# A change to a kernel

A Trainium2 kernel in raw Bass. Each change is traced through the code before it is run; then its result is given, and at the end why.

## The inputs

From the reference program:

~~~python
kernel_name = 'mk_vit_tower_cls_d1_tok_img256_r4_ca5121'
~~~

The reference program's inputs, by name, type and shape:

~~~text
x: float32 [128, 64, 64, 3]
cls_tok: float32 [1, 1, 64]
L0_tok_fc0_w: float32 [3, 32]
L0_tok_fc0_b: float32 [32]
L0_tok_sw0: float32 [32, 32, 20, 20]
L0_tok_cw0: float32 [32, 32]
L0_tok_cb0: float32 [32]
L0_tok_sw1: float32 [32, 32, 20, 20]
L0_tok_cw1: float32 [32, 32]
L0_tok_cb1: float32 [32]
L0_tok_sw2: float32 [32, 32, 20, 20]
L0_tok_cw2: float32 [32, 32]
L0_tok_cb2: float32 [32]
L0_tok_sw3: float32 [32, 32, 20, 20]
L0_tok_cw3: float32 [32, 32]
L0_tok_cb3: float32 [32]
L0_tok_fc1_w: float32 [32, 64]
L0_tok_fc1_b: float32 [64]
L0_tok_fc2_w: float32 [64, 1]
L0_tok_fc2_b: float32 [1]
L0_attn_in_w: float32 [64, 64]
L0_attn_in_b: float32 [64]
L0_attn_ln_g: float32 [64]
L0_attn_ln_b: float32 [64]
L0_attn_inproj_w: float32 [256, 64]
L0_attn_conv_w: float32 [128, 4]
L0_attn_conv_b: float32 [128]
L0_attn_xproj_w: float32 [48, 128]
L0_attn_dtproj_w: float32 [128, 16]
L0_attn_dtproj_b: float32 [128]
L0_attn_A_log: float32 [128, 16]
L0_attn_Dp: float32 [128]
L0_attn_outproj_w: float32 [64, 128]
L0_attn_out_w: float32 [64, 64]
L0_attn_out_b: float32 [64]
L0_attn_oln_g: float32 [64]
L0_attn_oln_b: float32 [64]
L0_ffn_gate_w: float32 [64, 16]
L0_ffn_gate_b: float32 [16]
L0_ffn_w1: float32 [16, 64, 128]
L0_ffn_b1: float32 [16, 128]
L0_ffn_w2: float32 [16, 128, 64]
L0_ffn_b2: float32 [16, 64]
L0_ffn_gamma: float32 [64]
L0_ffn_beta: float32 [64]
~~~

## The kernel

This version passes the check below. Parts that the changes do not touch are left out, as marked.

~~~python
import numpy as np
from contextlib import ExitStack
import concourse.bass as bass
from concourse import mybir
F32 = mybir.dt.float32
ACT = mybir.ActivationFunctionType
ALU = mybir.AluOpType
P = 128
B, H, W, CH, CIN = 128, 64, 64, 32, 3
M = 20
KR = 2 * M
CHUNK = 16
GI = 4
NG = CHUNK // GI
NCHUNK = B // CHUNK
LAYERS = 4
NB = 8
BC = 512
# ... lines 19 to 60 left out
def fno_program(nc, t, nchunk=NCHUNK):
    ctx = ExitStack()
    with ctx:
        def sb(name, shape):
            return ctx.enter_context(nc.sbuf_tensor(name, shape, F32))
        def sem(name):
            return ctx.enter_context(nc.semaphore(name))
# ... lines 68 to 84 left out
        S = sb("S", [P, 2, KG, CHUNK, HALF])
# ... lines 86 to 94 left out
        ev = [ctx.enter_context(nc.psum_tensor(f"ev{i}", [P, BC], F32)) for i in range(4)]
# ... lines 96 to 194 left out
        def _(sp):
            sp.nop().then_inc(stored, 16)
            def load_coords(chunk, g):
                rows = t["coords"][bass.ds(chunk * NG + g, 1), :, :].rearrange("a p n -> (a p) n")
# ... lines 199 to 208 left out
            with nc.allow_non_contiguous_dma(reason="small weights, once"):
                for dst, src in first_sp:
                    sp.dma_start(dst, src).then_inc(first_in, 16)
                load_coords(0, 1)
                sp.wait_ge(dve_cleared, len(zeroed_dve))
                for dst, src in once:
                    sp.dma_start(dst, src).then_inc(mixw_in, 16)
            sp.wait_ge(cleared, 2 + len(zeroed_pool))
            load_mix(0)
            def chunk_loads(chunk, more, last_coords=None):
# ... lines 219 to 233 left out
                for g in range(NG):
                    sp.wait_ge(rows_ready, chunk * NG + g + 2)
                    rows = t["maps"][bass.ds(chunk * NG + g, 1), :, :].rearrange("a p n -> (a p n)")
                    rows = rows.rearrange("(b a i q n w) -> a n i q b w", b=2, a=2, i=NB, q=4, n=2)
# ... lines 238 to 250 left out
        def _(pe):
            pe.nop().then_inc(g1_used, 1)
            pe.wait_ge(first_in, N_FIRST)
            def run(kind, chunk, ev0, ga0, layer):
# ... lines 255 to 313 left out
                def turn_d(g):
                    for i in range(TURN_D):
                        shared = g == 0 and i % 2
                        ps = ga_tile() if shared else ev_tile()
                        for s in range(4):
# ... lines 319 to 321 left out
                            rows = S[:, r, kg, b0:b0 + 2, :].rearrange("p b k -> p (b k)")
# ... lines 323 to 422 left out
                def last_group(g, v_at, fc2_before):
# ... lines 424 to 462 left out
                    at = n["ev"] + (2 if more else 0)
                    pe.wait_ge(ev_taken, ev0 + at - N_EV + 2)
# ... lines 465 to 521 left out
        def _(dve):
# ... lines 523 to 534 left out
            def run(kind, chunk, ev0, ga0, layer):
# ... lines 536 to 541 left out
                def take(dst, src):
                    dve.tensor_copy(dst, src).then_inc(ev_taken, 1)
# ... lines 544 to 576 left out
                def turn_x(g, part=range(0, TURN_X, 2)):
                    for i in part:
                        if kind != "last":
                            dve.wait_ge(xt_ready, xt_done(kind, chunk, layer) + NB * g + 2 * (i // 2) + 2)
                        take(x_X[:, g, BC * i:BC * i + BC], ev_tile()[:, :])
# ... lines 582 to 590 left out
                def maps(g):
                    dve.tensor_scalar(rows_out[:, g, :], ev_tile()[:, :], fc2_bias[:, :], None, ALU.add)\
# ... lines 593 to 629 left out
        def _(act):
            act.wait_ge(cleared, 2)
            with nc.allow_non_contiguous_dma(reason="small weights, once"):
                for dst, src in first_act:
                    act.dma_start(dst, src).then_inc(first_in, 16)
            act.nop().then_inc(ga_taken, 1)
            def run(kind, chunk, ev0, ga0, layer):
                n = 0
                def inverse_h():
                    m = n
                    for i in range(1, INV_T, 2):
                        act.wait_ge(ga_ready, ga0 + m + 1)
                        act.activation(V[0:HALF + KR, :, 4 * i:4 * i + 4],
                                       ga[m % N_GA][0:HALF + KR, :].rearrange("p (c n) -> p n c", n=P), ACT.Copy)\
# ... lines 644 to 646 left out
                if kind != "first":
                    for kg, k0 in [(1, 0), (1, MIX_K), (KG - 1, 0), (3, 0), (3, MIX_K)]:
# ... lines 649 to 653 left out
                        act.activation(s[:, 1, :, :, 1], z[:, :, :, 0], ACT.Copy, scale=-1.0)
                        act.activation(s[:, 1, :, :, 0], z[:, :, :, 1], ACT.Copy)
                        act.activation(s[:, 0], z, ACT.Copy).then_inc(ga_taken, 1)
                        n += 1
                    for i in range(1, TURN_D, 2):
                        act.wait_ge(ga_ready, ga0 + n + 1)
                        k0 = HALF * (4 * i // (2 * KG)) + J * (4 * i % (2 * KG))
                        act.activation(D[:, :, k0:k0 + 16], ga[n % N_GA][:, :].rearrange("p (k c) -> p c k", c=CH),
                                       ACT.Copy).then_inc(ga_taken, 1)
                        n += 1
                    n = inverse_h()
                for g in range(NG):
                    for i in range(NB):
                        act.wait_ge(ga_ready, ga0 + n - i + 2 * (i // 2) + 2)
                        f = ACT.Copy if kind == "first" else ACT.Gelu
                        bc, h0 = i % 2, 16 * (i // 2)
                        blocks = x_X[:, g, 2 * BC * (i // 2):2 * BC * (i // 2) + 2 * BC]
# ... lines 671 to 677 left out
                    def turn_x(i):
# ... lines 679 to 681 left out
                        act.activation(x_X[:, g, BC * i:BC * i + BC], ga[n % N_GA][:, :], ACT.Copy)\
                            .then_inc(ga_taken, 1)
                        return n + 1
                    def fc1(i):
                        for m in range(J * i, J * i + J):
# ... lines 687 to 691 left out
                            act.activation(g1[:, m % N_G1, :], ga[(n + m - J * i) % N_GA][:, :], ACT.Gelu,
                                           bias=fc1_bias[:, :]).then_inc(ga_taken, 1)
                        return n + J
                    def inverse_h_pair(i):
                        act.wait_ge(ga_ready, ga0 + n + 1)
                        act.activation(V[0:HALF + KR, HALF:P, 8 * i:8 * i + 8],
                                       ga[n % N_GA][0:HALF + KR, :].rearrange("p (c n) -> p n c", n=HALF), ACT.Copy)\
# ... lines 699 to 710 left out
DM, DI, DS, DTR, DC, WS = 64, 128, 16, 16, 4, 32
SEQ = H + 1
BLK = 2048
HB = BLK // 2
# ... lines 715 to 717 left out
NE, FF = 16, 128
# ... lines 719 to 721 left out
def token_program(nc, t):
    ctx = ExitStack()
    with ctx:
        def sb(name, shape, dt=F32):
            return ctx.enter_context(nc.sbuf_tensor(name, shape, dt))
        padded = []
        table = {}
        def sem(name, per_block=0):
            table[name] = (ctx.enter_context(nc.semaphore(name)), per_block)
            return name
        loads = []
        def load(name, shape, src):
            tile = sb(name, shape)
            loads.append((tile, src, tile))
            return tile
        def twice(name, cols, src):
            tile = sb(name, [P, cols])
            for hf in range(2):
                loads.append((tile[DM * hf:DM * hf + DM, :], src, tile))
            return tile
        def diagonal(name, rows, cols, src):
            tile = sb(name, [2 * rows, 2 * cols])
            padded.append(tile[:, :])
            for hf in range(2):
                loads.append((tile[rows * hf:rows * hf + rows, cols * hf:cols * hf + cols], src, tile))
            return tile
        def column(name, n, src):
            return load(name, [n, 1], src.rearrange("(p a) -> p a", a=1))
        def columns(name, src):
            return twice(name, 1, src.rearrange("(p a) -> p a", a=1))
        ident = load("t_ident", [P, P], t["dft"][:, 3 * DFT_N + 2 * P:3 * DFT_N + 3 * P])
        center = diagonal("center", DM, DM, t["center"])
        average = diagonal("average", DM, 1, t["average"][:, 0:1])
        iota = load("iota", [P, NE], t["iota"])
        cls = twice("cls", 1, t["cls"])
        in_w = diagonal("in_wt", DM, DM, t["in_w"])
        in_b = columns("in_b", t["in_b"])
        ln_g, ln_b = columns("ln_g", t["ln_g"]), columns("ln_b", t["ln_b"])
        inproj = twice("inproj", 2 * DI, t["inproj"])
# ... lines 761 to 770 stand in the diff
        Dp = column("Dp", DI, t["Dp"])
        outproj = load("outproj", [DI, DM], t["outproj"])
        out_w = diagonal("out_wt", DM, DM, t["out_w"])
        out_b = columns("out_b", t["out_b"])
        oln_g, oln_b = columns("oln_g", t["oln_g"]), columns("oln_b", t["oln_b"])
        gate_w = diagonal("gate_w", DM, NE, t["gate_w"])
        gate_b = sb("gate_b", [P, NE])
        w1 = twice("w1", NE * FF, t["w1"].rearrange("d e f -> d (e f)"))
        b1 = load("b1", [FF, NE], t["b1"])
# ... lines 780 to 782 left out
        eps, std_first = sb("eps", [P, 1]), sb("std_first", [P, 1])
        sel = sb("sel", [P, 32, P], BF16)
        xdt_t = sb("xdt_t", [DTR, DI])
        draw_w = sb("draw_w", [DI, DI])
        NT = HB // P
        raw = sb("raw", [P, NT, P])
        h0, res, nrm, xn, h1, out_t = [sb(n, [P, HB]) for n in ("h0", "res", "nrm", "xn", "h1", "out_t")]
        last_tok = sb("last_tok", [P, B // 2])
        sq = sb("sq", [P, HB])
        cen = sb("cen", [P, HB])
# ... lines 793 to 800 stand in the diff
        du_t = sb("du_t", [P, 2 * NT, DI])
        b_t = sb("b_t", [P, 2 * NT, DS])
        b_du = [sb(f"b_du{i}", [P, NT, DI]) for i in range(2)]
        hc = [sb(f"hc{i}", [DI, HB]) for i in range(2)]
        yz = sb("yz", [DI, BLK])
        bc_t, bc_sum = sb("bc_t", [P, 2, DS]), sb("bc_sum", [P, 2])
        logits = sb("logits", [P, 2 * NT, NE])
        top_v = sb("top_v", [P, 2 * NT, 8])
        top_i = sb("top_i", [P, 2 * NT, 8], U32)
# ... lines 810 to 813 left out
        gate_p = sb("gate_p", [P, NT, 3, 2 * NE], BF16)
        gate_r = sb("gate_r", [P, NT, 2 * NE])
        ident16 = sb("ident16", [P, P], BF16)
        hid = [sb(f"hid{i}", [FF, 2, BC]) for i in range(2)]
        hid_g = [sb(f"hid_g{i}", [FF, 2, BC]) for i in range(2)]
        psA = ctx.enter_context(nc.psum_tensor("psA", [P, BLK], F32))
        psB = ctx.enter_context(nc.psum_tensor("psB", [P, BLK], F32))
        first_tiles = {id(tile) for tile in (ident, center, average, cls, in_w, in_b, ln_g, ln_b, xproj, dtproj, A)}
        early = [(tile, src) for tile, src, of in loads if id(of) in first_tiles]
        later = [(tile, src) for tile, src, of in loads if id(of) not in first_tiles]
        N_ZERO = 1 + len(decay)
        NS_ALL = 2 * DS
        NC = HB // BC
        NM = NC * NE
        early_in, weights_in = sem("early_in"), sem("weights_in")
        zeroed, padded_ready, sel_ready = sem("zeroed"), sem("padded_ready"), sem("sel_ready")
        ident16_ready = sem("ident16_ready")
# ... lines 831 to 836 left out
        turned = sem("turned", NC)
        raw_free = sem("raw_free", NC)
        h0_ready = sem("h0_ready", NC)
        centered = sem("centered", 5 * NC)
        squared = sem("squared", 5 * NC)
        variance = sem("variance", 5 * NC)
        std_ready = sem("std_ready", 5 * NC)
        rstd_ready = sem("rstd_ready", 5 * NC)
        spread = sem("spread", 5 * NC)
        cen_ready = sem("cen_ready", 5 * NC)
        normed = sem("normed", 4 * NC)
        hin_ready = sem("hin_ready", NC)
        res_ready = sem("res_ready", NC)
        x_ready = sem("x_ready", NC)
        z_ready = sem("z_ready", 1)
        sz_ready = sem("sz_ready", 1)
# ... lines 853 to 864 stand in the diff
        du_turned, du_copied = sem("du_turned", NC), sem("du_copied", NC)
        b_scaled = sem("b_scaled", NS_ALL)
        decay_ready = sem("decay_ready", NS_ALL)
        scanned = sem("scanned", NS_ALL)
        hc_ready = sem("hc_ready", NS_ALL)
        y_added = sem("y_added", NS_ALL)
        yz_ready = sem("yz_ready", 1 + NC)
        proj_ready = sem("proj_ready", 2 * NC)
        hr_ready = sem("hr_ready", 3 * NC)
        gl_ready = sem("gl_ready", 1)
        top_ready = sem("top_ready", 1)
        ge_ready = sem("ge_ready", 1)
        gate_ready = sem("gate_ready", 1)
        gateT_ready, gate_copied = sem("gateT_ready", 1), sem("gate_copied", 1)
        gate_split, splitT_ready = sem("gate_split", 1), sem("splitT_ready", 1)
        hid_ready = sem("hid_ready", NM)
        g_ready = sem("g_ready", NM)
        relu_ready = sem("relu_ready", NM)
        gated = sem("gated", NM)
# ... lines 884 to 890 stand in the diff
                body(blk, BLK, WS)
            body(NBLK, TAIL, 1)
        def stand_alone(eng):
            eng.nop().then_inc(S_(wait_passed), 1)
        def counters(eng, blk):
            seen, before = {}, {}
            def base(per):
                if per not in before:
                    before[per] = blk * per if isinstance(blk, int) else eng.snap(blk * per)
                return before[per]
            def wait(name, k=None, unit=1):
                s, per = table[name]
                k = seen.get(name, 0) + 1 if k is None else k
                seen[name] = k
                eng.wait_ge(s, base(per * unit) + k * unit)
            wait.base = base
            return wait
        def S_(name):
            return table[name][0]
        def cut(w):
            return [(c, min(BC, w - c)) for c in range(0, w, BC)]
        def both(tile, w, c=0, n=None, rows=slice(None)):
            return tile[rows, :].rearrange("p (h n) -> p h n", h=2)[:, :, c:c + (w // 2 if n is None else n)]
        def paired(ps, c, n):
            return ps[:, 2 * c:2 * c + 2 * BC].rearrange("p (h n) -> p h n", h=2)[:, :, 0:n]
        def scans(w):
            return 2 if w == BLK else 1
        def piece(tile, w, s, rows=slice(None)):
            return tile[rows, HB * s:HB * s + HB] if w == BLK else both(tile, w, rows=rows)
# ... lines 920 to 924 left out
        def _(pool):
            for tile in padded:
                pool.memset(tile, 0.0).then_inc(S_(padded_ready), 1)
            pool.memset(eps[:, :], EPS).then_inc(S_(zeroed), 1)
# ... lines 929 to 932 left out
            pool.tensor_copy(ident16[:, :], ident[:, :]).then_inc(S_(ident16_ready), 1)
            pool.wait_ge(S_(ident16_ready), 1)
            for q in range(3):
                if q:
                    pool.wait_ge(S_(sel_ready), q)
                r = slice(32 * q, 32 * q + 32)
# ... lines 939 to 941 left out
        def _(sp):
            sp.nop().then_inc(S_(stored), 16)
            gpb = B // GI // NBLK
            def load_raw(blk):
                src = t["maps"][bass.ds(blk * gpb, gpb), :, :].rearrange("g p n -> (g p n)")
                for hf in range(2):
                    sp.dma_start(raw[:, :, DM * hf:DM * hf + DM],
                                 src.rearrange("(h j n w) -> h n j w", h=2, n=P, w=W)[hf]).then_inc(S_(maps_in), 16)
# ... lines 950 to 955 left out
            sp.wait_ge(S_(padded_ready), len(padded))
            with nc.allow_non_contiguous_dma(reason="small weights, once"):
                for dst, src in later:
                    sp.dma_start(dst[tuple(slice(None) for _ in dst.shape)], src).then_inc(S_(weights_in), 16)
                sp.dma_start(gate_b[:, :], t["gate_b"].rearrange("(a e) -> a e", a=1).to_broadcast([P, NE]))\
                    .then_inc(S_(weights_in), 16)
            with sp.Fori(0, NBLK - 1) as blk:
                sp.wait_ge(S_(raw_free), blk * NC + NC)
# ... lines 964 to 973 left out
        def _(pe):
            pe.wait_ge(S_(early_in), 16 * len(early))
            pe.transpose(psB[0:DTR, 0:DI], xproj[:, 0:DTR], ident[:, :]).then_inc(S_(xdt_turned), 1)
            pe.wait_ge(S_(xdt_ready), 1)
            pe.matmul(psB[:, BC:BC + DI], xdt_t[:, :], dtproj[:, :], start=True, stop=True).then_inc(S_(draw_w_made), 1)
            def body(blk, w, win):
                wait = counters(pe, blk)
                hw = w // 2
                nt, tp = max(hw // P, 1), min(hw, P)
                cuts = cut(hw)
                def packed(ps, lhs, rhs, c, n):
                    return pe.matmul(ps[:, c:c + n], lhs[:, :], rhs[:, c:c + n], start=True, stop=True)
                def layernorm(src, after):
                    for c, n in cuts:
                        wait(after)
                        packed(psA, center, src, c, n).then_inc(S_(centered), 1)
                    for c, n in cuts:
                        wait(squared)
                        for j in range(max(n // P, 1)):
                            last = pe.matmul(psB[0:tp, c + 2 * j:c + 2 * j + 2], sq[:, c + P * j:c + P * j + tp],
                                             average[:, :], start=True, stop=True)
                        last.then_inc(S_(variance), 1)
                    for c, n in cuts:
                        wait(rstd_ready)
                        stand_alone(pe)
                        for j in range(c // P, c // P + max(n // P, 1)):
                            for hf in range(2):
                                last = pe.matmul(psB[DM * hf:DM * hf + DM, HB + P * j:HB + P * j + tp],
                                                 rstd[0:tp, 2 * j + hf:2 * j + hf + 1].to_broadcast([tp, DM]),
                                                 ident[0:tp, 0:tp], start=True, stop=True)
                        last.then_inc(S_(spread), 1)
                if w == BLK:
# ... lines 1006 to 1008 left out
                    for j in range(NT):
                        last = pe.transpose(psA[:, P * j:P * j + P], raw[:, j, :], ident[:, :])
                        if (P * j + P) % BC == 0:
                            last.then_inc(S_(turned), 1)
                layernorm(h0, h0_ready)
                for c, n in cuts:
                    wait(normed)
                    packed(psA, in_w, nrm, c, n).then_inc(S_(hin_ready), 1)
                layernorm(res, res_ready)
                pe.wait_ge(S_(weights_in), 16 * (len(later) + 1))
                for c, n in cuts:
                    wait(normed)
                    stand_alone(pe)
                    for hf in range(2):
                        r = slice(DM * hf, DM * hf + DM)
                        at = 2 * c + BC * hf
                        last = pe.matmul(psA[:, at:at + n], inproj[r, 0:DI], nrm[r, c:c + n], start=True, stop=True)
                    last.then_inc(S_(x_ready), 1)
                for c, n in cuts:
                    for hf in range(2):
                        r = slice(DM * hf, DM * hf + DM)
                        last = pe.matmul(psB[:, HB * hf + c:HB * hf + c + n], inproj[r, DI:2 * DI], nrm[r, c:c + n],
                                         start=True, stop=True)
                last.then_inc(S_(z_ready), 1)
                rows = [(HB * hf + c + P * j, P) for c, n in cuts for hf in range(2) for j in range(BC // P)]
                if w < BLK:
                    rows = [(0, hw), (HB, hw)]
                for k, (c, n) in enumerate(cuts):
                    wait(u_ready)
                    for hf in range(2):
                        at = HB * hf + c
# ... lines 1040 to 1063 stand in the diff
                    m = len(rows) // len(cuts)
                    for j in range(m * k, m * k + m):
                        c, n = rows[j]
# ... lines 1067 to 1073 stand in the diff
                    for hf in range(2):
                        last = pe.matmul(psA[:, hw * hf:hw * hf + hw], bc_sum[0:tp, hf:hf + 1].to_broadcast([tp, DI]),
                                         ident[0:tp, 0:tp], start=True, stop=True)
                    last.then_inc(S_(bc_spread), 1)
                pe.wait_ge(S_(sel_ready), 3)
                ws = min(HB, w)
                slots = [psA[:, HB:2 * HB], psB[:, 0:HB], psB[:, HB:2 * HB]]
                for s in range(scans(w) if win > 1 else 0):
                    def spread_c(n, i):
                        for hf in range(2):
                            which = s if w == BLK else hf
                            at, m = (BC * hf, BC) if w == BLK else (hw * hf, hw)
                            c = BC * hf if w == BLK else 0
                            last = pe.matmul(slots[i % 3][:, at:at + m], sel[0:96, DS * which + n, :], parts[:, c:c + m],
                                             start=True, stop=True)
                        last.then_inc(S_(bc_ready), 1)
                    def turn_b(n, i):
                        wait(b_scaled, DS * s + n + 1)
                        stand_alone(pe)
                        for j in range(ws // P if w == BLK else 2):
                            m = P if w == BLK else hw
# ... lines 1095 to 1097 left out
                    def feed(n, which):
                        i = 2 * (DS * s + n) + which
# ... lines 1100 to 1102 left out
                    def add_y(n):
                        wait(hc_ready, DS * s + n + 1)
                        if s and n == 0:
                            wait(yz_ready, s)
                        for c, m in cut(ws):
                            last = pe.matmul(psA[:, c:c + m], ident[:, :], hc[n % 2][:, c:c + m],
                                             start=n == 0, stop=n == DS - 1)
                        last.then_inc(S_(y_added), 1)
                    for n in range(DS):
# ... lines 1112 to 1115 left out
                    add_y(DS - 1)
                for k, (c, n) in enumerate(cuts):
                    wait(yz_ready, scans(w) + k)
                    stand_alone(pe)
                    for hf in range(2):
                        last = pe.matmul(psB[DM * hf:DM * hf + DM, c:c + n], outproj[:, :],
                                         yz[:, HB * hf + c:HB * hf + c + n], start=True, stop=True)
                    last.then_inc(S_(proj_ready), 1)
                for c, n in cuts:
                    wait(hr_ready)
                    packed(psA, out_w, xn, c, n).then_inc(S_(proj_ready), 1)
                layernorm(xn, hr_ready)
                layernorm(h1, normed)
                for c, n in cuts:
                    wait(normed)
                    for j in range(c // P, c // P + max(n // P, 1)):
                        last = pe.matmul(psA[0:tp, 2 * NE * j:2 * NE * j + 2 * NE], xn[:, P * j:P * j + tp], gate_w[:, :],
                                         start=True, stop=True)
                last.then_inc(S_(gl_ready), 1)
                def first(e, c, n):
                    for hf in range(2):
                        r = slice(DM * hf, DM * hf + DM)
                        at = HB + BC * hf
                        last = pe.matmul(psA[:, at:at + n], w1[r, FF * e:FF * e + FF], xn[r, c:c + n],
                                         start=True, stop=True)
                    last.then_inc(S_(hid_ready), 1)
                def gates(i, e, c, n):
                    for hf in range(2):
                        at = HB * (i % 2) + BC * hf
                        last = pe.matmul(psB[:, at:at + n], sel[0:96, NE * hf + e, :], parts[:, c:c + n],
                                         start=True, stop=True)
                    last.then_inc(S_(g_ready), 1)
                def second(i, e, c, n):
                    wait(gated, i + 1)
                    stand_alone(pe)
                    for hf in range(2):
                        last = pe.matmul(psA[DM * hf:DM * hf + DM, c:c + n], w2[:, e, :], hid_g[i % 2][:, hf, 0:n],
# ... lines 1153 to 1158 left out
                for j in range(nt):
                    last = pe.transpose(psB[0:2 * NE, P * j:P * j + tp],
                                        gate[0:tp, 2 * j:2 * j + 2, :].rearrange("p a e -> p (a e)"), ident[0:tp, 0:tp])
                last.then_inc(S_(gateT_ready), 1)
                wait(gate_split)
                for j in range(nt):
                    last = pe.matmul(psB[0:96, HB + P * j:HB + P * j + tp],
                                     gate_p[0:tp, j, :, :].rearrange("p s a -> p (s a)"), ident16[0:tp, 0:tp],
# ... lines 1167 to 1172 left out
                for c, n in cuts:
                    packed(psA, b2, gate_t, c, n)
                wait(parts_ready)
                for i, (e, c, n) in enumerate(steps):
# ... lines 1177 to 1189 left out
        def _(act):
            act.wait_ge(S_(padded_ready), len(padded))
            with nc.allow_non_contiguous_dma(reason="small weights, once"):
                for dst, src in early:
                    act.dma_start(dst[tuple(slice(None) for _ in dst.shape)], src).then_inc(S_(early_in), 16)
            act.wait_ge(S_(early_in), 16 * len(early))
            act.wait_ge(S_(zeroed), N_ZERO)
            act.activation(A[:, :], A[:, :], ACT.Exp).then_inc(S_(a_ready), 1)
            act.wait_ge(S_(consts_ready), 1)
            def body(blk, w, win):
                wait = counters(act, blk)
                hw = w // 2
                nt, tp = max(hw // P, 1), min(hw, P)
                cuts = cut(hw)
                def sqrt_table():
                    act.activation(std_first[:, :], eps[:, :], ACT.Sqrt)
                def layernorm():
                    for c, n in cuts:
                        wait(centered)
                        act.activation(sq[:, c:c + n], psA[:, c:c + n], ACT.Square).then_inc(S_(squared), 1)
                    for c, n in cuts:
                        j, m = 2 * c // P, 2 * max(n // P, 1)
                        wait(variance)
                        act.activation(std[0:tp, j:j + m], psB[0:tp, c:c + m], ACT.Sqrt, bias=eps[0:tp, :])\
                            .then_inc(S_(std_ready), 1)
                    for c, n in cuts:
                        act.activation(cen[:, c:c + n], psA[:, c:c + n], ACT.Copy).then_inc(S_(cen_ready), 1)
                sqrt_table()
                layernorm()
                layernorm()
                wait(z_ready)
                act.activation(both(sz, w), both(psB, w), ACT.Silu).then_inc(S_(sz_ready), 1)
                for c, n in cuts:
# ... lines 1223 to 1240 stand in the diff
                    act.activation(du_t[0:tp, j, :], psA[0:tp, P * j.start:P * j.stop].rearrange("p (j d) -> p j d", d=DI),
                                   ACT.Copy).then_inc(S_(du_copied), 1)
                if win > 1:
                    wait(b_copied)
                    wait(du_copied, len(cuts))
                    stand_alone(act)
                for i in range(DS * scans(w) if win > 1 else 0):
                    s, n = i // DS, i % DS
                    if i >= 2:
                        wait(bc_ready, 2 * i - 3)
                    blocks = [NT * k + NT // 2 * s + j for k in range(NC) for j in range(NT // 2)] if w == BLK else range(2)
                    for j, at in enumerate(blocks):
                        ins = act.activation(b_du[i % 2][0:tp, j, :], du_t[0:tp, at, :], ACT.Copy,
                                             scale=b_t[0:tp, at, n:n + 1])
                    ins.then_inc(S_(b_scaled), 1)
                    if win > 1:
# ... lines 1257 to 1259 left out
                        src = piece(delta, w, s).rearrange("p (a b) -> p a b", b=WS)[:, :, 1:WS]
                        act.activation(d, src, ACT.Exp, scale=A[:, n:n + 1]).then_inc(S_(decay_ready), 1)
# ... lines 1262 to 1265 left out
                act.activation(gw[0:tp, 0, 0:2 * nt], gw[0:tp, 0, 0:2 * nt], ACT.Exp).then_inc(S_(ge_ready), 1)
                i = 0
                for c, n in cuts:
                    for e in range(NE):
# ... lines 1270 to 1272 left out
                        act.activation(hid[i % 2][:, :, 0:n],
                                       psA[:, HB:2 * HB].rearrange("p (h n) -> p h n", h=2)[:, :, 0:n], ACT.Relu,
                                       bias=b1[:, e:e + 1]).then_inc(S_(relu_ready), 1)
                        i += 1
                        if i == 1:
                            wait(gateT_ready)
                            act.activation(gate_t[:, 0:hw], psB[0:2 * NE, 0:hw], ACT.Copy).then_inc(S_(gate_copied), 1)
# ... lines 1280 to 1283 left out
        def _(dve):
            dve.wait_ge(S_(zeroed), N_ZERO)
            dve.wait_ge(S_(xdt_turned), 1)
            dve.tensor_copy(xdt_t[:, :], psB[0:DTR, 0:DI]).then_inc(S_(xdt_ready), 1)
            dve.wait_ge(S_(draw_w_made), 1)
            dve.tensor_copy(draw_w[:, :], psB[:, BC:BC + DI])
            dve.wait_ge(S_(a_ready), 1)
            dve.tensor_scalar(A[:, :], A[:, :], -1.0, None, ALU.mult).then_inc(S_(consts_ready), 1)
            dve.nop().then_inc(S_(out_ready), 1)
            def body(blk, w, win):
                wait = counters(dve, blk)
                n_link = [0]
                hw = w // 2
                nt, tp = max(hw // P, 1), min(hw, P)
                cuts = cut(hw)
                def mark(ins):
                    n_link[0] += 1
                    ins.then_inc(S_(chain), 1)
                    return n_link[0]
                def after(k):
                    dve.wait_ge(S_(chain), wait.base(CHAIN) + k)
                def link(ins):
                    after(mark(ins))
                def layernorm(dst, signal, g=None, b=None, add=None):
                    marks = []
                    for c, n in cuts:
                        j, m = 2 * c // P, 2 * max(n // P, 1)
                        wait(std_ready)
                        dve.reciprocal(rstd[0:tp, j:j + m], std[0:tp, j:j + m]).then_inc(S_(rstd_ready), 1)
                    for c, n in cuts:
                        wait(cen_ready)
                        wait(spread)
                        o, x, scale = dst[:, c:c + n], cen[:, c:c + n], psB[:, HB + c:HB + c + n]
                        if g is None:
                            dve.tensor_tensor(o, x, scale, ALU.mult).then_inc(S_(signal), 1)
                        else:
                            marks.append(mark(dve.scalar_tensor_tensor(out=o, in0=x, scalar=g[:, :], in1=scale,
                                                                       op0=ALU.mult, op1=ALU.mult)))
                    for (c, n), k in zip(cuts, marks):
                        o = dst[:, c:c + n]
                        after(k)
                        if add is None:
                            last = dve.tensor_scalar(o, o, b[:, :], None, ALU.add)
                        else:
                            last = dve.scalar_tensor_tensor(out=o, in0=o, scalar=b[:, :], in1=add[:, c:c + n],
                                                            op0=ALU.add, op1=ALU.add)
# ... lines 1330 to 1342 stand in the diff
                        wait(turned)
                        stand_alone(dve)
                        v = h0[:, c:c + n].rearrange("p (b t) -> p b t", t=H)
                        rows = psA[:, c:c + n].rearrange("p (b t) -> p b t", t=H)
                        dve.tensor_copy(v[:, :, 1:H], rows[:, :, 0:H - 1]).then_inc(S_(raw_free), 1)
                        dve.tensor_copy(v[:, :, 0:1], cls[:, :].rearrange("p (a b) -> p a b", a=1).to_broadcast([P, m, 1]))
                        dve.tensor_copy(last_tok[:, bass.ds(blk * (NC * m) + k * m, m)].rearrange("p (b a) -> p b a", a=1),
                                        rows[:, :, H - 1:H]).then_inc(S_(h0_ready), 1)
                else:
                    dve.wait_ge(S_(h0_ready), NBLK * NC)
                    dve.tensor_copy(h0[:, 0:hw], last_tok[:, :]).then_inc(S_(h0_ready), 1)
                layernorm(nrm, normed)
                for c, n in cuts:
                    wait(hin_ready)
                    dve.tensor_scalar(res[:, c:c + n], psA[:, c:c + n], in_b[:, :], None, ALU.add)\
                        .then_inc(S_(res_ready), 1)
                layernorm(nrm, normed, ln_g, ln_b)
                for c, n in cuts:
                    wait(x_ready)
                    o, x = both(conv, w, c, n), paired(psA, c, n)
                    ins = dve.tensor_scalar(o, x, conv_w[:, DC - 1:DC], None, ALU.mult)
                    if win > 1:
                        for s in range(1, DC):
                            link(ins)
                            for hf in range(2):
                                ow = o[:, hf, :].rearrange("p (a b) -> p a b", b=WS)[:, :, s:WS]
                                xw = x[:, hf, :].rearrange("p (a b) -> p a b", b=WS)[:, :, 0:WS - s]
# ... lines 1370 to 1398 stand in the diff
                    if win == 1:
                        dve.wait_ge(S_(bc_spread), 1)
                        link(dve.tensor_tensor(flat(hc[0], w), both(du, w), flat(psA, w), ALU.mult))
                        link(dve.scalar_tensor_tensor(out=both(yz, w), in0=both(u, w), scalar=Dp[:, :],
                                                      in1=flat(hc[0], w), op0=ALU.mult, op1=ALU.add))
                        dve.tensor_tensor(both(yz, w), both(yz, w), both(sz, w), ALU.mult).then_inc(S_(yz_ready), 1)
                        continue
                    for n in range(DS):
                        i = DS * s + n
                        wait(bc_ready, 2 * i + 1)
                        state, at = hs[i % 2], slots[2 * i % 3]
                        if i >= 2:
                            wait(hc_ready, i - 1)
                        if win > 1:
                            wait(decay_ready, i + 1)
                            dve.tensor_tensor_scan(state[:, :], decay[i % 2][:, :], at[0][:, at[1]:at[1] + HB], 0.0,
                                                   ALU.mult, ALU.add).then_inc(S_(scanned), 1)
                        else:
                            dve.tensor_copy(state[:, 0:w], at[0][:, at[1]:at[1] + w]).then_inc(S_(scanned), 1)
# ... lines 1418 to 1422 left out
                        dve.tensor_tensor(flat(hc[i % 2], w), flat(state, w), flat(slots[k][0], w, slots[k][1]), ALU.mult)\
                            .then_inc(S_(hc_ready), 1)
                    wait(y_added, DS * (s + 1))
                    last_scan = s == scans(w) - 1
                    if w == BLK and last_scan:
                        marks = []
                        for c, n in cuts:
                            at = slice(HB * s + c, HB * s + c + n)
                            marks.append(mark(dve.scalar_tensor_tensor(out=yz[:, at], in0=u[:, at], scalar=Dp[:, :],
                                                                       in1=psA[:, c:c + n], op0=ALU.mult, op1=ALU.add)))
                        for (c, n), k in zip(cuts, marks):
                            at = slice(HB * s + c, HB * s + c + n)
                            after(k)
                            dve.tensor_tensor(yz[:, at], yz[:, at], sz[:, at], ALU.mult).then_inc(S_(yz_ready), 1)
                    else:
                        link(dve.scalar_tensor_tensor(out=piece(yz, w, s), in0=piece(u, w, s), scalar=Dp[:, :],
                                                      in1=flat(psA, w), op0=ALU.mult, op1=ALU.add))
                        dve.tensor_tensor(piece(yz, w, s), piece(yz, w, s), piece(sz, w, s), ALU.mult)\
                            .then_inc(S_(yz_ready), 1)
                for c, n in cuts:
                    wait(proj_ready)
                    dve.tensor_tensor(xn[:, c:c + n], psB[:, c:c + n], res[:, c:c + n], ALU.add).then_inc(S_(hr_ready), 1)
                for c, n in cuts:
                    wait(proj_ready)
                    dve.tensor_scalar(xn[:, c:c + n], psA[:, c:c + n], out_b[:, :], None, ALU.add).then_inc(S_(hr_ready), 1)
                layernorm(h1, normed, oln_g, oln_b, h0)
                layernorm(xn, normed)
                m, a = 2 * nt, slice(0, tp)
                wait(gl_ready)
                link(dve.tensor_tensor(logits[a, 0:m, :], psA[a, 0:NE * m].rearrange("p (i e) -> p i e", e=NE),
                                       gate_b[a, :].rearrange("p (a e) -> p a e", a=1).to_broadcast([tp, m, NE]), ALU.add))
                stand_alone(dve)
                for i in range(m):
                    ins = dve.max(top_v[a, i, :], logits[a, i, :])
                link(ins)
                dve.tensor_tensor(gw[a, 0, 0:m], top_v[a, 0:m, 1], top_v[a, 0:m, 0], ALU.subtract)\
                    .then_inc(S_(top_ready), 1)
                for i in range(m):
                    ins = dve.max_index(top_i[a, i, :], top_v[a, i, :], logits[a, i, :])
                link(ins)
                link(dve.tensor_copy(top_f[a, 0:m, :], top_i[a, 0:m, 0:2]))
                wait(ge_ready)
                link(dve.tensor_scalar(gw[a, 1, 0:m], gw[a, 0, 0:m], 1.0, None, ALU.add))
                link(dve.reciprocal(gw[a, 1, 0:m], gw[a, 1, 0:m]))
                link(dve.tensor_tensor(gw[a, 2, 0:m], gw[a, 0, 0:m], gw[a, 1, 0:m], ALU.mult))
                for k, g in enumerate((gate, gate2)):
                    at = [tp, m, NE]
                    link(dve.tensor_tensor(g[a, 0:m, :], top_f[a, 0:m, k:k + 1].to_broadcast(at),
                                           iota[a, :].rearrange("p (a e) -> p a e", a=1).to_broadcast(at), ALU.is_equal))
                    link(dve.tensor_tensor(g[a, 0:m, :], g[a, 0:m, :],
                                           gw[a, 1 + k, 0:m].rearrange("p (n a) -> p n a", a=1).to_broadcast(at), ALU.mult))
                dve.tensor_tensor(gate[a, 0:m, :], gate[a, 0:m, :], gate2[a, 0:m, :], ALU.add).then_inc(S_(gate_ready), 1)
                wait(gate_ready)
                gate_v = gate[a, 0:m, :].rearrange("p (j h) e -> p j (h e)", h=2)
                link(dve.tensor_copy(gate_p[a, 0:nt, 0, :], gate_v))
                link(dve.tensor_tensor(gate_r[a, 0:nt, :], gate_v, gate_p[a, 0:nt, 0, :], ALU.subtract))
                link(dve.tensor_copy(gate_p[a, 0:nt, 1, :], gate_r[a, 0:nt, :]))
                dve.tensor_tensor(gate_p[a, 0:nt, 2, :], gate_r[a, 0:nt, :], gate_p[a, 0:nt, 1, :], ALU.subtract)\
                    .then_inc(S_(gate_split), 1)
                wait(splitT_ready)
                dve.tensor_copy(parts[:, 0:hw], psB[0:96, HB:HB + hw]).then_inc(S_(parts_ready), 1)
                i = 0
                for c, n in cuts:
                    for e in range(NE):
# ... lines 1487 to 1490 left out
                        at = HB * (i % 2)
                        dve.tensor_tensor(hid_g[i % 2][:, :, 0:n], hid[i % 2][:, :, 0:n],
                                          psB[:, at:at + HB].rearrange("p (h n) -> p h n", h=2)[:, :, 0:n], ALU.mult)\
                            .then_inc(S_(gated), 1)
                        i += 1
                        if i == NE + 2 or i == NE * len(cuts):
                            at = slice(0, min(hw, BC)) if i == NE + 2 or w < BLK else slice(BC, hw)
                            wait(hid_used, NE if i == NE + 2 else i)
                            dve.tensor_tensor(res[:, at], psA[:, at], xn[:, at], ALU.add).then_inc(S_(hr_ready), 1)
                dve.wait_ge(S_(stored), wait.base(32) + 16)
                layernorm(out_t, None, gamma, beta, h1).then_inc(S_(out_ready), 1)
                if w == BLK:
                    assert n_link[0] == CHAIN, n_link
            blocks(dve, body)
def lay_out(x):
# ... lines 1506 to 1510 left out
    out = {
# ... lines 1512 to 1520 left out
        "in_w": f["L0_attn_in_w"].T, "inproj": f["L0_attn_inproj_w"].T, "xproj": f["L0_attn_xproj_w"].T,
        "dtproj": f["L0_attn_dtproj_w"].T, "outproj": f["L0_attn_outproj_w"].T, "out_w": f["L0_attn_out_w"].T,
        "dt_b": f["L0_attn_dtproj_b"],
# ... lines 1524 to 1534 left out
def kernel(**inputs):
# ... lines 1536 to 1540 left out
    t["maps"] = nc.dram_tensor("maps", (B // GI, P, P), F32).ap()
# ... lines 1542 to 1550 left out
~~~

## The check

Each version is built for the chip and then run in the instruction-level simulator with its race detector on. The run must end, and the outputs must be finite and agree with the reference within bounds. A version can fail by a data race, a semaphore race, a deadlock, NaN or inf, wrong values, a read of memory that it has not written, or a refusal by the build. The simulator fills memory that was never written with NaN and refuses most reads of bytes that still belong to an earlier tile. The race detector takes semaphore waits and drains, with what follows from them, as order. Queue order serves between TensorE's matmuls and transposes, except in the row-tile case below; on another engine it does not order a compute instruction's write after an earlier compute instruction's read, whatever the distance. It also counts as data races, when nothing orders them, two engines on one PSUM bank and 32-partition quadrant, reads included; two matmuls from different row tiles of one tiling mode into one bank and quadrant; and two Pool instructions in which different Q7 cores both read or both write the same 16 partitions, the cores being counted from each operand's start partition. A wait on an engine's compute instruction covers its earlier compute instructions. Most reads of SBUF or PSUM bytes last written under another tensor's name are refused, padding included.

## Change 1, to the kernel above

~~~diff
--- before.py
+++ after.py
@@ -761,10 +761,6 @@
         conv_w = load("conv_w", [DI, DC], t["conv_w"])
         conv_b = column("conv_b", DI, t["conv_b"])
         xproj = load("xproj", [DI, DTR + 2 * DS], t["xproj"])
-        xc = sb("xc", [DI, 2, 2 * DS])
-        padded.append(xc[:, :, :].rearrange("p h n -> p (h n)"))
-        for hf in range(2):
-            loads.append((xc[:, hf, DS * hf:DS * hf + DS], t["xproj"][:, DTR + DS:DTR + 2 * DS], xc))
         dtproj = load("dtproj", [DTR, DI], t["dtproj"])
         dt_b = column("dt_b", DI, t["dt_b"])
         A = load("A", [DI, DS], t["A_log"])
@@ -793,8 +789,6 @@
         std, rstd = sb("std", [P, 2 * NT]), sb("rstd", [P, 2 * NT])
         conv, u, sz = sb("conv", [DI, BLK]), sb("u", [DI, BLK]), sb("sz", [DI, BLK])
         parts = sb("parts", [96, HB], BF16)
-        part2 = sb("part2", [32, HB], BF16)
-        rest = sb("rest", [32, HB])
         delta, du = sb("delta", [DI, BLK]), sb("du", [DI, BLK])
         decay = [sb(f"decay{i}", [DI, HB]) for i in range(2)]
         hs = [sb(f"hs{i}", [DI, HB]) for i in range(2)]
@@ -853,12 +847,11 @@
         conv_ready = sem("conv_ready", NC)
         u_ready = sem("u_ready", NC)
         draw_ready = sem("draw_ready", NC)
-        xbc_ready = sem("xbc_ready", 1)
+        c_split, cT_ready = sem("c_split", 1), sem("cT_ready", 1)
         parts_ready = sem("parts_ready", 2)
         abs_ready = sem("abs_ready", NC)
-        pos_ready = sem("pos_ready", NC)
-        exp_ready = sem("exp_ready", 1)
-        ln_ready = sem("ln_ready", 1)
+        exp_ready = sem("exp_ready", NC)
+        ln_ready = sem("ln_ready", NC)
         delta_ready = sem("delta_ready", NC)
         bc_ready = sem("bc_ready", 2 * NS_ALL)
         b_turned, b_copied = sem("b_turned", 1), sem("b_copied", 1)
@@ -884,7 +877,7 @@
         hid_used = sem("hid_used", NM)
         out_ready = sem("out_ready", 1)
         chain = sem("chain")
-        CHAIN = 34
+        CHAIN = 36
         block = ctx.enter_context(nc.Block())
         def blocks(eng, body):
             with eng.Fori(0, NBLK) as blk:
@@ -1040,24 +1033,17 @@
                         last = pe.matmul(psA[:, 2 * c + BC * hf:2 * c + BC * hf + n], draw_w[:, :], u[:, at:at + n],
                                          start=True, stop=True)
                     last.then_inc(S_(draw_ready), 1)
-                    if k == 0:
-                        wait(sz_ready)
-                    for hf in range(2):
-                        at = HB * hf + c
-                        last = pe.matmul(psB[0:2 * DS, c:c + n], xc[:, hf, :], u[:, at:at + n],
-                                         start=hf == 0, stop=hf == 1)
-                last.then_inc(S_(xbc_ready), 1)
+                wait(sz_ready)
                 for j, (c, n) in enumerate(rows):
-                    last = pe.matmul(psB[0:n, HB + DS * j:HB + DS * j + DS], u[:, c:c + n], xproj[:, DTR:DTR + DS],
-                                     start=True, stop=True)
-                if win == 1:
-                    for j, (c, n) in enumerate(rows):
-                        last = pe.matmul(psB[0:n, HB + BC + DS * j:HB + BC + DS * j + DS], u[:, c:c + n],
-                                         xproj[:, DTR + DS:DTR + 2 * DS], start=True, stop=True)
+                    last = pe.matmul(psB[0:n, HB + 2 * DS * j:HB + 2 * DS * j + 2 * DS], u[:, c:c + n],
+                                     xproj[:, DTR:DTR + 2 * DS], start=True, stop=True)
                 last.then_inc(S_(b_turned), 1)
-                wait(pos_ready, len(cuts))
                 if win > 1:
-                    wait(parts_ready)
+                    wait(c_split)
+                    for j in range(nt):
+                        last = pe.matmul(psB[0:96, P * j:P * j + P], gate_p[:, j, :, :].rearrange("p s a -> p (s a)"),
+                                         ident16[:, :], start=True, stop=True)
+                    last.then_inc(S_(cT_ready), 1)
                 for k in range(len(cuts) if win > 1 else 0):
                     wait(delta_ready)
                     stand_alone(pe)
@@ -1067,7 +1053,7 @@
                         last = pe.transpose(psA[0:n, P * j:P * j + P], du[:, c:c + n], ident[:, :])
                     last.then_inc(S_(du_turned), 1)
                 if win > 1:
-                    wait(b_copied)
+                    wait(parts_ready)
                     wait(du_copied, len(cuts))
                 else:
                     pe.wait_ge(S_(bc_summed), 1)
@@ -1223,18 +1209,18 @@
                     wait(conv_ready)
                     act.activation(both(u, w, c, n), both(conv, w, c, n), ACT.Silu, bias=conv_b[:, :])\
                         .then_inc(S_(u_ready), 1)
+                act.activation(std_first[:, :], eps[:, :], ACT.Exp)
                 for c, n in cuts:
                     wait(draw_ready)
                     act.activation(both(delta, w, c, n), paired(psA, c, n), ACT.Abs, bias=dt_b[:, :])\
                         .then_inc(S_(abs_ready), 1)
-                wait(b_turned)
+                    wait(abs_ready)
+                    act.activation(both(delta, w, c, n), both(delta, w, c, n), ACT.Exp, scale=-1.0)\
+                        .then_inc(S_(exp_ready), 1)
+                for c, n in cuts:
+                    wait(exp_ready)
+                    act.activation(both(delta, w, c, n), both(delta, w, c, n), ACT.Ln, bias=1.0).then_inc(S_(ln_ready), 1)
                 m = 2 * NT if w == BLK else 2
-                act.activation(b_t[0:tp, 0:m, :], psB[0:tp, HB:HB + DS * m].rearrange("p (j n) -> p j n", n=DS), ACT.Copy)\
-                    .then_inc(S_(b_copied), 1)
-                wait(abs_ready, len(cuts))
-                act.activation(both(delta, w), both(delta, w), ACT.Exp, scale=-1.0).then_inc(S_(exp_ready), 1)
-                wait(exp_ready)
-                act.activation(both(delta, w), both(delta, w), ACT.Ln, bias=1.0).then_inc(S_(ln_ready), 1)
                 for k in range(len(cuts) if win > 1 else 0):
                     wait(du_turned)
                     j = slice(m // len(cuts) * k, m // len(cuts) * (k + 1))
@@ -1330,13 +1316,6 @@
                         if signal is not None:
                             last.then_inc(S_(signal), 1)
                     return None if g is None else last
-                def split(src):
-                    c = slice(0, hw)
-                    link(dve.tensor_copy(parts[0:32, c], src))
-                    link(dve.tensor_tensor(rest[:, c], src, parts[0:32, c], ALU.subtract))
-                    link(dve.tensor_copy(part2[:, c], rest[:, c]))
-                    dve.tensor_copy(parts[32:64, c], part2[:, c])
-                    dve.tensor_tensor(parts[64:96, c], rest[:, c], part2[:, c], ALU.subtract).then_inc(S_(parts_ready), 1)
                 if w == BLK:
                     m = BC // H
                     for k, (c, n) in enumerate(cuts):
@@ -1370,29 +1349,46 @@
                                 ins = dve.scalar_tensor_tensor(out=ow, in0=xw, scalar=conv_w[:, DC - 1 - s:DC - s],
                                                                in1=ow, op0=ALU.mult, op1=ALU.add)
                     ins.then_inc(S_(conv_ready), 1)
+                marks = []
                 for c, n in cuts:
                     wait(abs_ready)
-                    dve.tensor_scalar(both(du, w, c, n), paired(psA, c, n), dt_b[:, :], 0.0, ALU.add, ALU.max)\
-                        .then_inc(S_(pos_ready), 1)
-                wait(xbc_ready)
+                    marks.append(mark(dve.tensor_scalar(both(du, w, c, n), paired(psA, c, n), dt_b[:, :], 0.0,
+                                                        ALU.add, ALU.max)))
+                wait(b_turned)
+                m = len(cuts) * 2 * max(min(hw, BC) // P, 1)
+                bc_v = psB[0:tp, HB:HB + 2 * DS * m].rearrange("p (j s n) -> p s j n", s=2, n=DS)
+                dve.tensor_copy(b_t[0:tp, 0:m, :], bc_v[:, 0]).then_inc(S_(b_copied), 1)
                 if win > 1:
-                    split(psB[0:2 * DS, 0:hw])
+                    c_v = psB[:, HB:HB + BC].rearrange("p (k h j s n) -> p s k j h n", k=NC, h=2, s=2, n=DS)[:, 1]
+                    def rows_of(tile):
+                        return tile.rearrange("p (k j) (h n) -> p k j h n", k=NC, h=2)
+                    for k in range(NC):
+                        ins = dve.tensor_copy(rows_of(gate_p[:, :, 0, :])[:, k], c_v[:, k])
+                    link(ins)
+                    for k in range(NC):
+                        ins = dve.tensor_tensor(rows_of(gate_r[:, :, :])[:, k], c_v[:, k],
+                                                rows_of(gate_p[:, :, 0, :])[:, k], ALU.subtract)
+                    link(ins)
+                    link(dve.tensor_copy(gate_p[:, :, 1, :], gate_r[:, :, :]))
+                    dve.tensor_tensor(gate_p[:, :, 2, :], gate_r[:, :, :], gate_p[:, :, 1, :], ALU.subtract)\
+                        .then_inc(S_(c_split), 1)
                 else:
                     wait(b_copied)
-                    link(dve.tensor_tensor(bc_t[0:tp, :, :], b_t[0:tp, 0:2, :],
-                                           psB[0:tp, HB + BC:HB + BC + 2 * DS].rearrange("p (j n) -> p j n", n=DS),
-                                           ALU.mult))
+                    link(dve.tensor_tensor(bc_t[0:tp, :, :], b_t[0:tp, 0:2, :], bc_v[:, 1], ALU.mult))
                     dve.tensor_reduce(bc_sum[0:tp, :], bc_t[0:tp, :, :], mybir.AxisListType.X, ALU.add)\
                         .then_inc(S_(bc_summed), 1)
-                wait(ln_ready)
-                wait(pos_ready, len(cuts))
-                marks = []
-                for c, n in cuts:
+                pos, marks = marks, []
+                for (c, n), k in zip(cuts, pos):
+                    wait(ln_ready)
+                    after(k)
                     marks.append(mark(dve.tensor_tensor(both(delta, w, c, n), both(delta, w, c, n), both(du, w, c, n), ALU.add)))
                 for (c, n), k in zip(cuts, marks):
                     after(k)
                     dve.tensor_tensor(both(du, w, c, n), both(delta, w, c, n), both(u, w, c, n), ALU.mult)\
                         .then_inc(S_(delta_ready), 1)
+                if win > 1:
+                    wait(cT_ready)
+                    dve.tensor_copy(parts[:, :], psB[0:96, 0:HB]).then_inc(S_(parts_ready), 1)
                 wait(delta_ready, len(cuts))
                 slots = [(psA, HB), (psB, 0), (psB, HB)]
                 for s in range(scans(w)):
~~~

### Trace

1. Hunks in order.
 - `xc`, its padding and two loads go.
 - `part2` and `rest` go.
 - Semaphores: `xbc_ready` and `pos_ready` go, `c_split` and `cT_ready` come; `exp_ready` and `ln_ready` become NC per block.
 - `CHAIN` goes from 34 to 36.
 - PE: the accumulated C product is dropped. B and C are made together in psB[HB:HB+512], and C is turned by `ident16` matmuls from `gate_p` into psB[0:96, 0:HB].
 - PE: `wait(b_copied)` becomes `wait(parts_ready)`.
 - ACT: an Exp of `eps` goes into `std_first`, Exp and Ln run per cut, and the `b_t` copy is removed.
 - DVE: `split` is removed.
 - DVE: pos uses marks, DVE copies `b_t`, C is split in `gate_p`/`gate_r`, and `parts` is copied at the end.

2. Removed loads. `padded_ready` is waited on with `len(padded)` and `weights_in` with `16 * (len(later) + 1)`, so both counts follow. `xproj` is in `first_tiles`, and PE waits for `early_in` before anything else. Closed.

3. Chain count for one full block. `split` held 3 links, which are gone. Pos adds 2 marks, and the C split adds 3 links (gate_p piece 0, gate_r, gate_p piece 1). 34 - 3 + 2 + 3 = 36, so the assertion holds. The tail's base is NBLK * 36.

4. Layout for BLK. `rows` index is 8k + 4hf + j, 32 columns each, 16 rows = 512 columns, exactly bank HB..HB+511 of psB. `c_v` splits 512 as k=2, h=2, j=4, s=2, n=16, the same order. `gate_p[:, 4k+j, piece, 16h+n]` receives it. The turn for index j' writes psB[(piece, h, n), 128j'], and token column 128(4k+j) equals c + 128j. Rows 32*piece + 16h + n are what `sel[0:96, DS * which + n, :]` selected before. Each slice has three free dimensions, which `s3s3d3_tt` holds, and the subtract takes only one input from PSUM. Tail: hw = 64, m = 1*2*1 = 2, so `bc_v` covers HB:HB+64, written by two matmuls on 64 partitions. Closed.

5. PSUM use. Could PE write psB while ACT still reads z? `wait(sz_ready)` stands before the rows. The turn writes psB 0:HB after `wait(c_split)`, and its reader waits for `cT_ready`. `spread_c` overwrites psB halves after `wait(parts_ready)`, whose DVE copy is later than the `b_t` copy and the split reads. On psA, DVE's pos read waits for `abs_ready`, so it is apart from ACT's. The du transposes for k=0 use 0:1024 after `delta_ready` 1 and k=1 uses 1024:2048 after 2, both later than pos. Tail: `bc_summed` is later on DVE than pos. Closed.

6. ACT in place. Abs cut 0, `wait(abs_ready)`, Exp cut 0, then cut 1; Ln waits for `exp_ready` 1 and 2. DVE takes `ln_ready` 1, 2 and `after(k)` of the pos marks. A full block raises each by 2, and the tail by 1 from base 2*NBLK. The extra write of `std_first` comes after waits whose producers waited for `squared`, which covers the earlier Sqrt into it. Closed.

7. Reuse. `b_t`: ACT's reads in the previous block come before its `u_ready`, which PE waits on before `b_turned`. `gate_p`: the previous gate matmuls precede `b_turned` on PE, and the later gate split comes after DVE's `wait(cT_ready)`. `gate_r`: its last read precedes `c_split`, PE waits for that, and DVE then waits for `cT_ready`. `parts`: the old readers are PE matmuls before `cT_ready`. Its count stays 2 per full block and 1 in the tail. Closed.

8. Deadlock. PE raises `b_turned`, DVE raises `c_split`, and PE raises `cT_ready` then waits for `delta_ready`. DVE raises that from `ln_ready` without needing PE, then takes `cT_ready` and raises `parts_ready`. PE goes on to du and the scans. No cycle.

9. New operand on PE: `ident16[:, :]` as moving data of the turn. Who writes it, and what orders that write before block 0's turn? The writer is Pool: `pool.tensor_copy(ident16[:, :], ident[:, :]).then_inc(S_(ident16_ready), 1)`. The printed waiter on `ident16_ready` is Pool itself. PE's path from Pool was `pe.wait_ge(S_(sel_ready), 3)`: Pool raises `sel_ready` after its `ident16_ready` wait, so that wait covered the gate matmul's use of `ident16`. The new turn stands before that line. In block 0 PE reads `ident16` after `early_in`, `xdt_ready`, the block's layernorm waits, `weights_in`, `u_ready`, `sz_ready` and `c_split`.

10. Can the order reach PE indirectly? `early_in` comes from ACT's DMAs, after `padded_ready`, which counts the padding memsets that precede the copy. `weights_in` comes from SP's DMAs after the same `padded_ready`. ACT and DVE wait for `zeroed` up to `N_ZERO = 1 + len(decay)` = 3: the `eps` memset stands before the `ident16` copy, and the decay memsets are in left-out lines (929 to 932 by place). A wait on them covers only Pool's earlier instructions, not the later copy. `c_split` comes from DVE, whose printed waits ahead of block 0's `c_split` in `token_program` reach, besides DVE itself, only PE, ACT and `zeroed`. Lines 1006 to 1008 and 950 to 955 are left out; the printed lines show no `ident16_ready` wait outside Pool. The Trainium skill states that engines run in parallel and synchronize only through semaphores, so being much earlier in time gives no order.

11. Correction check on step 9: does queue order help? Pool and PE are different queues, so none applies. The second block's turn is covered by block 0's `sel_ready` wait, and block 0's is not. The pair is Pool's write of `ident16` in SBUF against PE's read in the turn, and it exists on every schedule.

12. Weighing. Layout, chain count, semaphore totals, bank use and buffer reuse all close. The one fault is the unordered read of `ident16` in block 0, ahead of the `sel_ready` wait that used to cover it. In simulated time Pool's copy has probably landed, so the values would be right, yet a detector that counts only waits and drains as order should report it. The forecast is a data race on `ident16`, with the left-out lines as the only reservation.

Verdict before the run: it fails with a data race (chance of passing: 13 in 100).

### Result

The version failed with a data race.

~~~text
RaceCondition: Single-core race (core 0)
READ(ident16) without proper synchronization with prior op WRITE(ident16) which is Pool instruction #1042, but this READ is only synchronized with Pool instructions through #1041.
Prior Instruction I-9007 :  PL TensorCopy wait:S[zeroed]>=3 out=[dt.bfloat16@ident16_set:[[128, 128], [1, 128]]] in=[dt.float32@t_ident_set:[[128, 128], [1, 128]]]  update:S[ident16_ready]++1
Current Instruction I-9258 :  PE Matmult wait:S[c_split]>=R[PE_tmp_9111] out=[dt.float32@psB_set:[[2048, 96], [1, 128]]] in=[dt.bfloat16@ident16_set:[[128, 128], [1, 128]], dt.bfloat16@gate_p_set:[[768, 128], [1, 96]]] start_tensor_calc=True stop_tensor_calc=True tile_size=(128, 128) tile_position=(0, 0) 
~~~

## Trying a fix

Steps 9 and 10 found this fault. The message's I-9007 is Pool instruction #1042, the `ident16` copy; the PE Matmult I-9258 reads it knowing Pool only through #1041. Waiting for `ident16_ready` before the turn supplies the missing order without requiring all of `sel_ready` early.

~~~diff
--- before.py
+++ after.py
@@ -1040,4 +1040,5 @@
                 last.then_inc(S_(b_turned), 1)
                 if win > 1:
+                    pe.wait_ge(S_(ident16_ready), 1)
                     wait(c_split)
                     for j in range(nt):
~~~

The copy itself raises `ident16_ready` to 1, so PE's new wait orders it before every turn, and the gate matmuls remain behind `sel_ready`. The copy's printed wait is only `zeroed`, which needs nothing from this point of PE, so a deadlock is unlikely. No block total changes, because the semaphore is raised once and only read here. The remaining risk is a second race in the new C split or in the left-out lines, hidden by this one. Chance of passing: 83 in 100.

The patched version passed the check.

The run confirms that a PE wait on `ident16_ready` before the turn removes the race and that the rest of the change then passes; the patched version was not run on a chip. The patch cures the fault: the increment sits on the copy itself. It gives up nothing of the change and holds PE only until that copy is done. The tail has `win` 1, skips the turn and needs no such wait there.

## Why change 1 failed

The deciding rule is in the check's description and in the Trainium skill's architecture overview: engines run separate streams and synchronize only through semaphores, and a wait on an engine's compute instruction covers that instruction and its earlier compute instructions, not a later one. Before the change, PE first used `ident16` in the gate matmuls, behind `pe.wait_ge(S_(sel_ready), 3)`. A chip is exposed too, because nothing kept PE from reading `ident16` before it was written. Whether Pool is ever that late on a chip was not run.

The trace in hindsight. The forecast was right, and by the true cause. Step 9 decided it: it asked who writes `ident16` and found that the new read precedes the `sel_ready` wait. Step 10 excluded `zeroed` as cover, and the message agrees. The recount of `CHAIN` in step 3 holds. The reservation about left-out lines in steps 10 and 12 is settled: none of them orders the copy before the read. Step 9's claim about where Pool raises `sel_ready` rested partly on left-out lines. The patched version keeps the rest of the change, so the layout, counts and reuse closed in steps 3 to 8 hold in the simulator. The remark in step 12 that the values would be right was not tested by itself.

To carry over. When a change makes an engine read a constant earlier than before, find the instruction that writes it and check that a wait covering that very instruction, made by the reading engine or reaching it through another engine's waits, comes before the new read; a wait that covers only the writer engine's earlier instructions is not enough.
